# A change to a kernel

A Trainium2 kernel in raw Bass. Each change is traced through the code before it is run; then its result is given, and at the end why.

## The inputs

From the reference program:

~~~python
kernel_name = 'mk_sandwich_d1_jaxref_r8_a1d1c3'
~~~

The reference program's inputs, by name, type and shape:

~~~text
L0_attn_x: float32 [16, 512, 128]
L0_attn_Wq: float32 [128, 128]
L0_attn_bq: float32 [128]
L0_attn_Wk: float32 [128, 32]
L0_attn_bk: float32 [32]
L0_attn_Wv: float32 [128, 32]
L0_attn_bv: float32 [32]
L0_attn_Wo: float32 [128, 128]
L0_attn_bo: float32 [128]
L0_ffn_wqkv: float32 [2, 128, 1536]
L0_ffn_q_scale: float32 [2, 64]
L0_ffn_k_scale: float32 [2, 64]
L0_ffn_wo: float32 [2, 512, 128]
L0_ffn_ln_g: float32 [2, 128]
L0_ffn_ln_b: float32 [2, 128]
L0_ffn_w1: float32 [2, 128, 682]
L0_ffn_b1: float32 [2, 682]
L0_ffn_w2: float32 [2, 341, 128]
L0_ffn_b2: float32 [2, 128]
~~~

## The kernel

This version passes the check below. Parts that the changes do not touch are left out, as marked.

~~~python
from contextlib import ExitStack
import numpy as np
import concourse.bass as bass
from concourse import mybir
F32 = mybir.dt.float32
F32R = mybir.dt.float32r
BF16 = mybir.dt.bfloat16
I32 = mybir.dt.int32
ALU = mybir.AluOpType
ACT = mybir.ActivationFunctionType
AX = mybir.AxisListType.X
P = 128
B, T, D = 16, 512, 128
TT = T // P
EPS = 1e-5
MASKED = -1e30
# ... lines 17 to 22 left out
ROWS = P // G1
# ... lines 24 to 45 left out
    def __init__(self, parts):
        self.parts = parts
        self.base, self.k = 0, 0
    def body(self, b):
        p1, p2, p3 = self.parts
        self.base = p1 if isinstance(b, int) and b == 0 else b * (p1 + p2 + p3) + (p1 - p3)
        self.k = 0
    def epilogue(self):
        p1, p2, p3 = self.parts
        self.base, self.k = B * (p1 + p2 + p3) - p3, 0
# ... lines 56 to 64 left out
    def one(b, slot, first=False, last=False):
        for t in tallies:
            t.body(b)
        body(b, slot, first, last)
        for t in tallies:
            t.check(sum(t.parts) - (t.parts[2] if first else 0) - (t.parts[0] if last else 0))
    one(0, 0, first=True)
# ... lines 72 to 78 left out
def sandwich_kernel(nc, x, Wq, bq, Wk, bk, Wv, bv, Wo, bo, wqkv, q_scale, k_scale, wo, ln_g, ln_b, w1, b1, w2, b2,
# ... lines 80 to 82 left out
    with ExitStack() as whole:
        def sem(name):
            return whole.enter_context(nc.semaphore(name))
        def resident(name, shape, dt=F32):
            return whole.enter_context(nc.sbuf_tensor(name, shape, dt))
        ident = resident("ident", [P, P])
        ident_bf = resident("ident_bf", [P, P], BF16)
# ... lines 90 to 103 left out
    for instruction in rsqrt_steps(dve, y, v, t):
        step(instruction())
def causal_attention(nc, sem, ident, ident_bf, x1_v, u, x_v, Wq, bq, Wk, bk, Wv, bv, Wo, bo, cos1, sin1):
    with ExitStack() as ctx:
        def sb(name, shape, dt=F32):
            return ctx.enter_context(nc.sbuf_tensor("a_" + name, shape, dt))
        def banks(name, n):
            return ctx.enter_context(nc.psum_tensor("a_" + name, [P, n, 512], F32))
# ... lines 112 to 127 left out
        qT = sb("qT", [P, 2, J1, T], F32R)
        qmT = sb("qmT", [P, 2, T], F32R)
        kT = sb("kT", [P, 2, G1, T], F32R)
        v = sb("v", [P, 2, TT, G1, ROWS])
        probs = sb("probs", [P, 2, NU, 512])
        oT = sb("oT", [P, 2, T])
        rden = sb("rden", [P, TT, G1])
# ... lines 135 to 141 left out
        s_bank = banks("s", 2)
        st_bank = banks("st", 3)
        o_bank = banks("o", 1)[:, 0]
# ... lines 145 to 152 left out
        LOADS, CONSTS_MADE = 10, 13
# ... lines 154 to 158 left out
            def task(name, *args):
                if name in tasks:
                    tasks[name](*args)
# ... lines 162 to 214 left out
        nothing = lambda *a: None
# ... lines 216 to 307 left out
            def step(instruction, stats=False):
                n = steps.next()
                if not isinstance(n, int) or n > 0:
                    dve.wait_ge(dve_step, n)
                    if stats:
                        dve.memset(pause[:], 0.0)
                instruction().then_inc(dve_step, 1)
# ... lines 315 to 324 left out
            def normed(dst, src, which, whole=None):
                for t in range(TT):
                    last = dve.tensor_scalar(dst(t), src(t), mv_2[:, which, t, 0:1], rstd_2[:, which, t:t + 1], ALU.subtract, ALU.mult)
                    if whole and not t:
                        last.then_inc(whole, 1)
                return last
# ... lines 331 to 359 left out
            def scores(b, slot, j, c):
                i, gs = CHUNKS[c]
                n = (b * J1 + j) * NCH + c
                dve.wait_ge(scores_filled, n + 1)
                w = (i + 1) * P
                dve.tensor_reduce(qpack[:, slot, i, j, gs[0]:gs[-1] + 1, NEG_MAX],
                                  s_bank[:, (j * NCH + c) % 2, 0:w * len(gs)].rearrange("p (g s) -> p g s", g=len(gs)),
                                  AX, ALU.max, negate=True).then_inc(maxed, 1)
# ... lines 368 to 399 left out
        def _(pe):
# ... lines 401 to 434 left out
            def max_turn(b, slot, j):
                pe.wait_ge(maxed, (b * J1 + j + 1) * NCH)
                act_turn(lambda t: qpack[:, slot, t, j, :, :].rearrange("p g r -> p (g r)"))
# ... lines 438 to 475 left out
            def o_turn(b, slot, j):
                pe.wait_ge(o_copied, b * J1 + j + 1)
                n = for_dve.next()
                pe.wait_ge(dve_bank_copied, n)
                for t in range(TT):
                    last = pe.transpose(dve_bank[:, t * P:(t + 1) * P], oT[:, j % 2, t * P:(t + 1) * P], ident[:])
                last.then_inc(dve_bank_filled, 1)
                steps.next()
# ... lines 484 to 502 left out
            program(pe, [for_act, for_dve, steps], scores, units, dict(
                norm=norm, x_turn=x_turn, project=project, k_turn=k_turn, q_turn=q_turn, max_turn=max_turn, pv=pv,
                o_turn=o_turn, attn_turn=attn_turn, out_project=out_project, last_norms=last_norms, u_turn=u_turn))
DEPTH, HEADS, DH, WIN = 2, 8, 64, 64
INNER = HEADS * DH
PAIRS = HEADS // 2
HID = int(D * 4 * 2 / 3)
HC = -(-HID // P)
HREST = HID - (HC - 1) * P
SPAN = P + WIN
QK_SCALE = 8.0
def xpos_tables():
    half = np.arange(0, DH, 2, dtype=np.float32)
# ... lines 516 to 518 left out
    base = ((half + 0.4 * DH) / (1.4 * DH)).astype(np.float64)
    scale = base[None, :] ** (((t - T // 2) / float(WIN // 2)).astype(np.float64)[:, None])
    two = lambda a, sign=1.0: np.concatenate([sign * a, a], axis=1)
    q_by, k_by = scale * QK_SCALE, 1.0 / scale
# ... lines 523 to 550 stand in the diff
    @property
    def at(self):
        return {c: self.base[c] + self.k[c] for c in COUNTED}
    def task(self, name, l, b, slot, *args):
        if name == "project":
            self.projected[args] = self.at
        if name in self.tasks:
            self.tasks[name](l, b, slot, *args, at=self.projected[args] if name == "sums" else self.at)
# ... lines 559 to 567 stand in the diff
            if isinstance(b, int):
                self.k[c] += b * whole
            else:
# ... lines 571 to 581 stand in the diff
        begins = before and isinstance(here[1], int) and here[1] == 0
        for s in range(STEPS2):
            if ends and s == 0:
# ... lines 585 to 617 stand in the diff
            self.layer(l)
            self.body((l, B - 1), 1, (l, B - 2), (l + 1, 0))
            self.body((l + 1, 0), 0, (l, B - 1), (l + 1, 1))
        l = DEPTH - 1
# ... lines 622 to 632 stand in the diff
        def sb(name, shape, dt=F32):
            return ctx.enter_context(nc.sbuf_tensor("b_" + name, shape, dt))
        def banks(name, n):
            return ctx.enter_context(nc.psum_tensor("b_" + name, [P, n, 512], F32))
        w_high = sb("w_high", [D, 3 * INNER], F32R)
        w_low = sb("w_low", [D, 3 * INNER], F32R)
# ... lines 639 to 670 stand in the diff
        stats, mv, pause = sb("stats", [P, TT, 6]), sb("mv", [P, TT, 2]), sb("pause", [P, 1])
        var, rstd, tmp4 = (sb(n, [P, TT]) for n in ("var", "rstd", "tmp4"))
        hid = sb("hid", [P, HC, T])
# ... lines 674 to 710 stand in the diff
            def load(sem, count, loads):
                assert len(loads) == count
                for dst, src in loads:
                    sp.dma_start(dst, src).then_inc(sem, 16)
            def load_attn(l, b, slot, at):
# ... lines 716 to 718 left out
                load(attn_loaded, ATTN_LOADS, [
                    (tab, tab2), (w_raw, one(Wqkv, l).rearrange("a p n -> (a p) n")),
                    (scales[:, 0, :], one(q_scale, l).to_broadcast([P, DH])),
                    (scales[:, 1, :], one(k_scale, l).to_broadcast([P, DH]))])
# ... lines 723 to 729 stand in the diff
                    loads += [(w1[:, half, 0:HID], one(W1, l)[:, :, half * HID:(half + 1) * HID].rearrange("a p n -> (a p) n")),
                              (b1r[:, half, 0:HID], one(B1, l)[:, half * HID:(half + 1) * HID])]
                load(ffn_loaded, FFN_LOADS, loads)
            def load_products(l, b, slot, at):
                if at_start(l, b):
                    sp.wait_ge(w2_zeroed, 1)
                else:
                    sp.wait_ge(x_freed, at["x"])
                load(products_loaded, PRODUCT_LOADS, [
# ... lines 739 to 770 stand in the diff
                pool.wait_ge(w1_freed, at["w1"] + 1)
                if not at_start(l, b) or i > 0:
                    pool.wait_ge(c_made, n)
# ... lines 774 to 781 left out
                                                  table(x, lo), ALU.mult)
                last.then_inc(pool_step, 1)
# ... lines 784 to 790 stand in the diff
            def weights_attn(l, b, slot, at):
                act.wait_ge(attn_loaded, (l + 1) * ATTN_LOADS * 16)
                act.copy(w_high[:], w_raw).then_inc(split_made, 1)
            def weights_ffn(l, b, slot, at):
# ... lines 795 to 798 left out
            def h(l, b, slot, at):
                act.copy(h_high[LOW, :], ds_u(b, LOW, slice(0, T))).then_inc(high_made, 1)
                act.copy(h_high[UP, 1:T], ds_u(b, UP, slice(0, T - 1))).then_inc(high_made, 1)
# ... lines 802 to 808 stand in the diff
                    act.wait_ge(ss_made, n)
                if not at_start(l, b) or i >= 2:
                    act.wait_ge(a_made, n - 1)
                    act.wait_ge(c_made, n - 1)
                act.activation(sq[:], w_banks[:], ACT.Square).then_inc(squared, 1)
# ... lines 814 to 844 stand in the diff
                act.copy(h2[UP, 1:T], x2[UP, 0:T - 1]).then_inc(h2_made, 1)
            def gates(l, b, slot, at):
                for c, (name, bank) in enumerate(work_banks):
# ... lines 848 to 859 stand in the diff
                    self.n = at["dve"]
                def __call__(self, instruction):
# ... lines 862 to 864 left out
            def weights_attn(l, b, slot, at):
# ... lines 866 to 877 left out
            def weights_ffn(l, b, slot, at):
                step = Steps(at)
# ... lines 880 to 902 left out
            def rs_(l, b, slot, at):
                step = Steps(at)
# ... lines 905 to 907 left out
            def scale(l, b, slot, i, at):
                n = seq(l, b) * TT + i
                dve.wait_ge(c_made, n + 1)
# ... lines 911 to 942 stand in the diff
            def stat(l, b, slot, at):
                step = Steps(at)
# ... lines 945 to 955 left out
            def rstd_(l, b, slot, at):
# ... lines 957 to 959 left out
            def values(l, b, slot, at):
                for c, (name, bank) in enumerate(work_banks):
                    dve.wait_ge(filled[name], at[name] + 1)
                    r = slice(0, P if c < HC - 1 else HREST)
                    dve.scalar_tensor_tensor(hid[r, c, :], bank[r, :], bias[r, c:c + 1], hid[r, c, :], ALU.add,
                                             ALU.mult).then_inc(freed[name], 1)
            def down(l, b, slot, at):
# ... lines 967 to 978 stand in the diff
                if not at_start(l, b):
                    for name in freed:
                        pe.wait_ge(freed[name], at[name])
                for half in range(2):
                    for c in range(HC):
                        r = P if c < HC - 1 else HREST
# ... lines 985 to 991 stand in the diff
            def project(l, b, slot, i, at):
                if i == 0:
                    pe.wait_ge(low_made, seq(l, b) + 1)
# ... lines 995 to 1070 stand in the diff
                last.then_inc(x_filled, 1)
            def stat(l, b, slot, at):
                pe.wait_ge(h2_made, seq(l, b) + 1)
# ... lines 1074 to 1077 left out
            def rstd_(l, b, slot, at):
# ... lines 1079 to 1088 left out
            def gates(l, b, slot, at):
                pe.wait_ge(x_freed, at["x"])
                up(1, at)
            def values(l, b, slot, at):
                up(0, at)
            def down(l, b, slot, at):
                pe.wait_ge(x_freed, at["x"])
# ... lines 1096 to 1103 stand in the diff
        sb = lambda name, shape: ctx.enter_context(nc.sbuf_tensor("c_" + name, shape, F32))
        groups, tiles = B // GROUP, GROUP * TT
        uf = sb("uf", [D, 2, GROUP, T])
# ... lines 1107 to 1111 left out
        rstd, shift = (sb(n, [P, 2, tiles]) for n in ("rstd", "shift"))
        pause = sb("pause", [P, 1])
        bank = ctx.enter_context(nc.psum_tensor("c_bank", [P, 2, GROUP, TT * D], F32))
        copied, turned, dve_step, normed, made = (sem("c_" + n) for n in "copied turned dve_step normed made".split())
# ... lines 1116 to 1132 left out
            def one(g, slot, first, last):
                if not last:
                    load(g + 1, 1 - slot)
                sp.wait_ge(made, g + 1)
                sp.dma_start(of_group(out_v, g), y[:, slot].rearrange("p s (i d) -> p s i d", i=TT)).then_inc(stored[slot], 16)
# ... lines 1138 to 1143 left out
            def copy(g, slot):
                if not early(g):
                    act.wait_ge(turned, g - 1)
                act.copy(uf[:, slot], of_group(u, g)).then_inc(copied, 1)
# ... lines 1148 to 1162 left out
            def one(g, slot, first, last):
                pool.wait_ge(loaded[slot], (g - slot) * 8 + 16)
                pool.wait_ge(normed, g + 1)
                pool.tensor_tensor(y[:, slot], y[:, slot], x1[:, slot], ALU.add).then_inc(made, 1)
# ... lines 1167 to 1169 left out
            def one(g, slot, first, last):
                pe.wait_ge(copied, g + 1)
                if not early(g):
                    pe.wait_ge(normed, g - 1)
                for n in range(tiles):
                    t = slice(n % TT * P, (n % TT + 1) * P)
                    last_one = pe.transpose(bank[:, slot, n // TT, t], uf[:, slot, n // TT, t], ident[:])
                last_one.then_inc(turned, 1)
# ... lines 1178 to 1182 left out
                def step(instruction):
                    instruction.then_inc(dve_step, 1)
                    count[0] = count[0] + 1
                    dve.wait_ge(dve_step, count[0])
# ... lines 1187 to 1201 left out
def kernel(**inputs):
# ... lines 1203 to 1210 left out
    args = [nc.dram_tensor(n, a.shape, _mybir.dt.from_np(a.dtype), kind="ExternalInput").ap() for n, a in arrays.items()]
    args.append(nc.dram_tensor("out_0", (B, T, D), _mybir.dt.float32, kind="ExternalOutput").ap())
# ... lines 1213 to 1215 left out
~~~

## The check

Each version is built for the chip and then run in the instruction-level simulator with its race detector on. The run must end, and the outputs must be finite and agree with the reference within bounds. A version can fail by a data race, a semaphore race, a deadlock, NaN or inf, wrong values, a read of memory that it has not written, or a refusal by the build. The simulator fills memory that was never written with NaN and refuses most reads of bytes that still belong to an earlier tile. The race detector takes semaphore waits and drains, with what follows from them, as order. Queue order serves between TensorE's matmuls and transposes, except in the row-tile case below; on another engine it does not order a compute instruction's write after an earlier compute instruction's read, whatever the distance. It also counts as data races, when nothing orders them, two engines on one PSUM bank and 32-partition quadrant, reads included; two matmuls from different row tiles of one tiling mode into one bank and quadrant; and two Pool instructions in which different Q7 cores both read or both write the same 16 partitions, the cores being counted from each operand's start partition. A wait on an engine's compute instruction covers its earlier compute instructions. Most reads of SBUF or PSUM bytes last written under another tensor's name are refused, padding included.

## Change 1, to the kernel above

~~~diff
--- before.py
+++ after.py
@@ -523,28 +523,32 @@
     rows = np.stack([np.stack([two(wave(angle) * q_by, sign), two(wave(angle) * k_by, sign)], axis=1)
                      for wave, sign in ((np.cos, 1.0), (np.sin, -1.0))], axis=1)
     return np.ascontiguousarray(rows.reshape(TT, P, 2, 2, DH).transpose(1, 0, 2, 3, 4).astype(np.float32))
-STEPS2 = 2 * HEADS
+STEPS2 = 16
+WINS = T // WIN
+VW = DH + 2
 NORM2 = 2 + 11
 USES = {
     "weights_ffn": dict(w0=1, w1=1, x=1, dve=1),
     "project": dict(w0=1, w1=1, x=1), "rs": dict(dve=1 + 11), "turn": dict(w0=1, w1=1),
-    "recip": dict(dve=3), "den": dict(x=1), "spread": dict(w0=1, w1=1, x=1), "spread_last": dict(x=1), "out": dict(x=1),
+    "max_turn": dict(x=1), "o_norm": dict(dve=1), "o_turn": dict(w0=1), "out": dict(x=1),
     "stat": dict(x=1, dve=NORM2), "rstd": dict(x=1), "gates": dict(w0=1, w1=1, x=1), "values": dict(w0=1, w1=1, x=1),
     "down": dict(x=1),
 }
-PART1B = [(1, "h"), (2, "low"), (3, "project", 0), (4, "sums", 0), (4, "project", 1), (5, "sums", 1),
-          (5, "project", 2), (7, "sums", 2), (7, "project", 3), (9, "sums", 3), (9, "rs"), (9, "scale", 0),
-          (11, "scale", 1), (11, "scale", 2), (11, "turn", 0), (12, "turn", 1), (12, "scale", 3), (13, "turn", 2),
-          (14, "turn", 3)]
-PART3B = [(0, "recip"), (1, "den"), (2, "spread"), (3, "spread_last"), (4, "out"), (4, "shift"), (7, "stat"),
-          (9, "rstd"), (10, "gates"), (11, "values"), (12, "down")]
+PREPARE = [(1, "h"), (2, "low"), (3, "project", 0), (4, "sums", 0), (4, "project", 1), (5, "sums", 1),
+           (5, "project", 2), (7, "sums", 2), (7, "project", 3), (8, "v_shift"), (9, "sums", 3), (9, "rs"), (9, "scale", 0),
+           (11, "scale", 1), (11, "scale", 2), (11, "turn", 0), (12, "turn", 1), (12, "scale", 3), (13, "turn", 2),
+           (14, "turn", 3)]
+ATTEND = [(0, "scores", 0), (1, "scores", 1), (2, "scores", 2), (3, "scores", 3), (4, "max_turn"), (5, "probs", 0),
+          (6, "pv", 0), (6, "o_norm", 0), (7, "probs", 1), (7, "pv", 1), (7, "o_norm", 1), (8, "o_turn", 0),
+          (8, "pv", 2), (8, "o_norm", 2), (9, "probs", 2), (9, "pv", 3), (9, "o_norm", 3), (10, "o_turn", 1),
+          (10, "pv", 4), (10, "o_norm", 4), (11, "probs", 3), (11, "pv", 5), (11, "o_norm", 5), (12, "o_turn", 2),
+          (12, "pv", 6), (12, "o_norm", 6), (13, "pv", 7), (13, "o_norm", 7), (15, "o_turn", 3)]
+FINISH = [(0, "out"), (1, "shift"), (3, "stat"), (5, "rstd"), (6, "gates"), (7, "values"), (9, "down")]
 COUNTED = ("w0", "w1", "x", "dve")
-TOTALS = {c: tuple(sum(USES.get(t[1], {}).get(c, 0) for t in part) for part in (PART1B, PART3B)) for c in COUNTED}
+TOTALS = {c: tuple(sum(USES.get(t[1], {}).get(c, 0) for t in part) for part in (PREPARE, ATTEND, FINISH)) for c in COUNTED}
 class Walk:
-    def __init__(self, eng, scores, turn_probs, pv, tasks, copies_first=False, sequences=True):
-        self.eng, self.scores, self.turn_probs, self.pv, self.tasks = eng, scores, turn_probs, pv, tasks
-        self.copies_first = copies_first
-        self.sequences = sequences
+    def __init__(self, eng, tasks):
+        self.eng, self.tasks = eng, tasks
         self.projected = {}
         self.base = dict.fromkeys(COUNTED, 0)
         self.k = dict.fromkeys(COUNTED, 0)
@@ -559,9 +563,9 @@
         for c, n in USES.get(name, {}).items():
             self.k[c] += n
     def enter(self, l, b, after_last=False):
-        for c, (p1, p3) in TOTALS.items():
+        for c, (p1, p2, p3) in TOTALS.items():
             w = USES["weights_ffn"].get(c, 0)
-            whole = p1 + p3
+            whole = p1 + p2 + p3
             early = isinstance(b, int) and b == 0 and not (isinstance(l, int) and l == 0)
             self.base[c] = l * (B * whole + w)
             self.k[c] = 0 if early else w
@@ -571,11 +575,6 @@
                 self.base[c] = self.base[c] + b * whole
             first = isinstance(l, int) and isinstance(b, int) and l == b == 0
             self.k[c] += (0 if after_last else p1) - (0 if first else p3)
-    def lagging(self, here, before, slot, s, lag, do):
-        if s >= lag:
-            do(*here, slot, s - lag)
-        elif before:
-            do(*before, 1 - slot, s - lag + STEPS2)
     def body(self, here, slot, before, after):
         self.enter(*here)
         ends = before and isinstance(here[1], int) and here[1] == B - 1 and after
@@ -585,33 +584,29 @@
                 self.task("load_attn", *after, slot)
             if ends and s == 2:
                 self.task("weights_attn", *after, slot)
-            for at, name, *args in PART3B:
+            for at, name, *args in FINISH:
                 if at == s and before:
                     self.task(name, *before, 1 - slot, *args)
                     if begins and name == "out":
                         self.task("load_ffn", *here, slot)
                     if begins and name == "down":
                         self.task("load_products", *here, slot)
-            self.lagging(here, before, slot, s, 2, self.turn_probs)
-            if self.copies_first:
-                self.lagging(here, before, slot, s, 3, self.pv)
-            self.scores(*here, slot, s, at=self.at)
-            if not self.copies_first:
-                self.lagging(here, before, slot, s, 3, self.pv)
-            for at, name, *args in PART1B:
+            for at, name, *args in ATTEND:
+                if at == s:
+                    self.task(name, *here, slot, *args)
+            for at, name, *args in PREPARE:
                 if at == s and after:
                     self.task(name, *after, 1 - slot, *args)
         if begins:
             self.task("weights_ffn", *here, slot)
     def layer(self, l):
-        if self.sequences:
-            with self.eng.Fori(1, B - 2, 2) as b:
-                self.body((l, b), 1, (l, b - 1), (l, b + 1))
-                self.body((l, b + 1), 0, (l, b), (l, b + 2))
+        with self.eng.Fori(1, B - 2, 2) as b:
+            self.body((l, b), 1, (l, b - 1), (l, b + 1))
+            self.body((l, b + 1), 0, (l, b), (l, b + 2))
     def run(self):
         for name in ("load_attn", "load_ffn", "load_products", "weights_attn", "weights_ffn"):
             self.task(name, 0, 0, 0)
-        for _, name, *args in PART1B:
+        for _, name, *args in PREPARE:
             self.task(name, 0, 0, 0, *args)
         self.body((0, 0), 0, None, (0, 1))
         with self.eng.Fori(0, DEPTH - 1) as l:
@@ -622,11 +617,7 @@
         self.layer(l)
         self.body((l, B - 1), 1, (l, B - 2), None)
         self.enter(l, B, after_last=True)
-        for s in range(STEPS2, STEPS2 + 3):
-            if s < STEPS2 + 2:
-                self.turn_probs(l, B - 1, 1, s - 2)
-            self.pv(l, B - 1, 1, s - 3)
-        for _, name, *args in PART3B:
+        for _, name, *args in FINISH:
             self.task(name, l, B - 1, 1, *args)
 def local_layers(nc, sem, ident, ident_bf, u, Wqkv, q_scale, k_scale, Wo, ln_g, ln_b, W1, B1, W2, B2, tab2):
     with ExitStack() as ctx:
@@ -639,32 +630,35 @@
         wo = sb("wo", [P, PAIRS, D])
         w1c = sb("w1c", [D, 2, HC * P])
         w2 = sb("w2", [P, HC, D])
+        w1 = sb("w1", [D, 2, HC * P])
+        b1r = sb("b1r", [1, 2, HC * P])
+        b2r = sb("b2r", [1, D])
         g_col, b_col = sb("g_col", [D, 1]), sb("b_col", [D, 1])
         bias = sb("bias", [P, 8])
         scales = sb("scales", [P, 2, DH])
         tabs = sb("tabs", [P, TT, 2, 2, DH])
         center = sb("center", [D, D])
-        ones = sb("ones", [P, ROWS])
-        sel_f = sb("sel_f", [P, 2 * HEADS, DH])
-        sel = sb("sel", [P, PAIRS, P], F32R)
-        mask_q = sb("mask_q", [P, 2, SPAN], BF16)
+        ones = sb("ones", [P, 1])
+        sel = sb("sel", [P, HEADS, P], F32R)
+        span = sb("span", [P, SPAN], BF16)
+        mask_q = sb("mask_q", [P, TT, P], BF16)
+        mask_k = sb("mask_k", [P, TT, 2, WIN], BF16)
         h_high, h_low = sb("h_high", [D, T], F32R), sb("h_low", [D, T], F32R)
         raw = sb("raw", [P, 2, 2, INNER])
         sq = sb("sq", [P, 2, INNER])
         part_b = sb("part_b", [P, 2, INNER])
         qk = sb("qk", [P, TT, 2, INNER])
         ss, rs, tmp = (sb(n, [P, TT * 2 * HEADS]) for n in ("ss", "rs", "tmp"))
-        qT = sb("qT", [P, 2, PAIRS, 2, T])
-        kT = sb("kT", [P, 2, PAIRS, T])
-        v = sb("v", [P, 2, TT, INNER])
-        neg_max = sb("neg_max", [P, 2, HEADS, TT])
-        dens = sb("dens", [P, 2, HEADS, TT])
-        probs = sb("probs", [P, 2, 2, WIN + SPAN])
-        pT = sb("pT", [P, 2, 2 * P + 2 * WIN])
-        o_raw = sb("o_raw", [P, PAIRS, T])
-        rden = sb("rden", [P, HEADS, TT])
-        rpack = sb("rpack", [P, TT, P])
-        rT = sb("rT", [P, T], F32R)
+        qT = sb("qT", [P, 2, PAIRS, T])
+        kT = sb("kT", [P, 2, PAIRS, WIN + T])
+        v = sb("v", [P, 2, TT, HEADS, VW])
+        v_even = sb("v_even", [P, 2, TT, HEADS, VW])
+        neg_max = sb("neg_max", [P, TT, P])
+        mT = sb("mT", [P, T], F32R)
+        pT = sb("pT", [P, 2, 2, T])
+        sel_f = pT[:, 0].rearrange("p a (h n) -> p (a h) n", n=P)
+        rden = sb("rden", [P, TT])
+        o = sb("o_norm", [P, 2, TT, 2, DH])
         oT = sb("oT", [P, PAIRS, T])
         x2 = sb("x2", [D, T])
         h2 = sb("h2", [D, T])
@@ -674,37 +668,31 @@
         idle = qk[:].rearrange("p i x n -> p (i x n)")
         tab = idle[:, 0:TT * 4 * DH].rearrange("p (i s x d) -> p i s x d", i=TT, s=2, x=2)
         w_raw = idle[:, TT * 4 * DH:TT * 4 * DH + 3 * INNER]
-        idle = oT[:].rearrange("p c t -> p (c t)")
-        w1 = idle[:, 0:2 * HC * P].rearrange("p (h n) -> p h n", h=2)
-        b1r = idle[0:1, 2 * HC * P:4 * HC * P].rearrange("p (h n) -> p h n", h=2)
-        b2r = idle[0:1, 4 * HC * P:4 * HC * P + D]
         w_banks = banks("w", 2)
         x_bank = banks("x", 1)[:, 0]
         s_bank = banks("s", 2)
-        pt_bank = banks("pt", 2)
+        st_bank = banks("st", 2)
         o_bank = banks("o", 1)[:, 0]
         w0_bank, w1_bank = w_banks[:, 0], w_banks[:, 1]
-        (consts_made, qT_zeroed, w2_zeroed, attn_loaded, ffn_loaded, products_loaded, w0_filled, w0_freed, w1_filled, w1_freed, x_filled, x_freed, dve_step, high_made,
-         low_made, split_made, tabs_made, squared, ss_made, a_made, pool_step, c_made, scaled, scores_filled, maxed,
-         probs_made, pt_filled, pt_copied, pv_done, o_copied, h2_made) = (sem("b_" + n) for n in
-         """consts_made qT_zeroed w2_zeroed attn_loaded ffn_loaded products_loaded w0_filled w0_freed w1_filled w1_freed x_filled x_freed dve_step high_made
-         low_made split_made tabs_made squared ss_made a_made pool_step c_made scaled scores_filled maxed
-         probs_made pt_filled pt_copied pv_done o_copied h2_made""".split())
+        (consts_made, w2_zeroed, attn_loaded, ffn_loaded, products_loaded, w0_filled, w0_freed, w1_filled, w1_freed,
+         x_filled, x_freed, dve_step, high_made, low_made, split_made, tabs_made, squared, ss_made, a_made, pool_step,
+         c_made, scaled, scores_filled, maxed, probs_filled, probs_made, v_shifted, pv_done, o_normed, h2_made) = (
+            sem("b_" + n) for n in
+            """consts_made w2_zeroed attn_loaded ffn_loaded products_loaded w0_filled w0_freed w1_filled w1_freed
+            x_filled x_freed dve_step high_made low_made split_made tabs_made squared ss_made a_made pool_step
+            c_made scaled scores_filled maxed probs_filled probs_made v_shifted pv_done o_normed h2_made""".split())
         work_banks = (("w0", w0_bank), ("w1", w1_bank), ("x", x_bank))
         filled = dict(w0=w0_filled, w1=w1_filled, x=x_filled)
         freed = dict(w0=w0_freed, w1=w1_freed, x=x_freed)
-        nothing = lambda *a, **k: None
         seq = lambda l, b: l * B + b
-        chunk = lambda l, b, s: seq(l, b) * STEPS2 + s
         at_start = lambda l, b: isinstance(l, int) and isinstance(b, int) and l == b == 0
         ATTN_LOADS, FFN_LOADS, PRODUCT_LOADS = 4, 7, 3
-        CONSTS_MADE = 18
+        CONSTS_MADE = 27
         block = ctx.enter_context(nc.Block())
         def ds_u(b, rows, cols):
             return u[rows, bass.ds(b, 1), cols].rearrange("p a t -> p (a t)")
         LOW, UP = slice(0, DH), slice(DH, P)
-        def window(k):
-            return slice(2 * P + (1 - k) * WIN, 2 * P + (2 - k) * WIN)
+        half_rows = lambda n: slice(DH * (n % 2), DH * (n % 2) + DH)
         @block.sync
         def _(sp):
             one = lambda a, l: a[bass.ds(l, 1)]
@@ -723,7 +711,7 @@
             def load_ffn(l, b, slot, at):
                 if not at_start(l, b):
                     sp.wait_ge(x_freed, at["x"])
-                loads = [(b2r, one(B2, l)),
+                loads = [(b2r[:], one(B2, l)),
                          (g_col[:], one(ln_g, l).rearrange("a (p n) -> (a p) n", n=1)),
                          (b_col[:], one(ln_b, l).rearrange("a (p n) -> (a p) n", n=1))]
                 for half in range(2):
@@ -739,32 +727,45 @@
                     (wo[:], one(Wo, l).rearrange("a (c p) n -> p (a c) n", p=P)),
                     (w2[0:HREST, HC - 1, :], one(W2, l)[:, (HC - 1) * P:HID, :].rearrange("a p n -> (a p) n")),
                     (w2[:, 0:HC - 1, :], one(W2, l)[:, 0:(HC - 1) * P, :].rearrange("a (c p) n -> p (a c) n", p=P))])
-            Walk(sp, nothing, nothing, nothing, dict(load_attn=load_attn, load_ffn=load_ffn, load_products=load_products),
-                 sequences=False).run()
+            def v_shift(l, b, slot, at):
+                if at_start(l, b):
+                    sp.wait_ge(consts_made, CONSTS_MADE)
+                sp.wait_ge(x_freed, at["x"])
+                sp.dma_start(v_even[LOW, slot], v[LOW, slot]).then_inc(v_shifted, 16)
+                sp.dma_start(v_even[UP, slot, 1:TT], v[UP, slot, 0:TT - 1]).then_inc(v_shifted, 16)
+            Walk(sp, dict(load_attn=load_attn, load_ffn=load_ffn, load_products=load_products, v_shift=v_shift)).run()
         @block.gpsimd
         def _(pool):
             pool.memset(w2[:], 0.0).then_inc(w2_zeroed, 1)
-            zero = [center[:], mask_q[:], sel_f[:], probs[:], rpack[:], h_high[:].bitcast(F32),
+            zero = [center[:], span[:], sel_f, neg_max[:], kT[:, :, :, 0:WIN], v_even[:], h_high[:].bitcast(F32),
                     h_low[:].bitcast(F32), h2[:], hid[:]]
             for a in zero:
                 pool.memset(a, 0.0).then_inc(consts_made, 1)
             pool.memset(ones[:], 1.0).then_inc(consts_made, 1)
-            n = len(zero) + 1
+            pool.memset(v[:, :, :, :, DH:VW], 1.0).then_inc(consts_made, 1)
+            pool.memset(mask_q[LOW, 0, 0:WIN], MASKED).then_inc(consts_made, 1)
+            pool.memset(mask_k[UP, 0, 0, :], MASKED).then_inc(consts_made, 1)
+            n = len(zero) + 4
             pool.wait_ge(consts_made, n)
             select = lambda a, op, fill, base, pattern, mult: pool.affine_select(
                 out=a, in_=a, compare_op=op, fill=fill, base=base, pattern=pattern, channel_multiplier=mult).then_inc(consts_made, 1)
             select(center[:], ALU.not_equal, 1.0, 0, [[-1, D]], 1)
-            for half in range(2):
-                select(sel_f[:, half * HEADS:(half + 1) * HEADS, :], ALU.not_equal, 1.0, -half * HEADS, [[-1, HEADS], [0, DH]], 1)
-            select(mask_q[:], ALU.is_ge, MASKED, 0, [[0, 2], [1, SPAN]], -1)
-            pool.wait_ge(consts_made, n + 4)
-            select(mask_q[:], ALU.is_ge, MASKED, WIN, [[0, 2], [-1, SPAN]], 1)
-            pool.tensor_tensor(sel[:].rearrange("p c n -> p (c n)"), sel_f[:, 0:HEADS, :].rearrange("p h d -> p (h d)"),
-                               sel_f[:, HEADS:2 * HEADS, :].rearrange("p h d -> p (h d)"), ALU.add).then_inc(consts_made, 1)
+            select(sel_f, ALU.not_equal, 1.0, 0, [[-1, HEADS], [0, P]], 1)
+            select(span[:], ALU.is_ge, MASKED, 0, [[1, SPAN]], -1)
+            pool.wait_ge(consts_made, n + 3)
+            select(span[:], ALU.is_ge, MASKED, WIN, [[-1, SPAN]], 1)
+            pool.tensor_copy(sel[:], sel_f).then_inc(consts_made, 1)
             pool.tensor_scalar(center[:], center[:], -1.0 / D, None, ALU.add).then_inc(consts_made, 1)
-            pool.wait_ge(consts_made, n + 7)
-            select(mask_q[:, 1, :], ALU.is_ge, MASKED, -WIN, [[1, SPAN]], 0)
-            assert n + 8 == CONSTS_MADE, n + 8
+            pool.wait_ge(consts_made, n + 6)
+            wide = lambda rows, lo, hi, count: span[rows, lo:hi].rearrange("p (a c) -> p a c", a=1).to_broadcast([DH, count, hi - lo])
+            pool.tensor_copy(mask_q[LOW, 1:TT, :], wide(LOW, 0, P, TT - 1)).then_inc(consts_made, 1)
+            pool.tensor_copy(mask_q[LOW, 0, WIN:P], span[LOW, WIN:P]).then_inc(consts_made, 1)
+            pool.tensor_copy(mask_q[UP, :, :], wide(UP, WIN, SPAN, TT)).then_inc(consts_made, 1)
+            pool.tensor_copy(mask_k[LOW, :, 1, :], wide(LOW, WIN, P, TT)).then_inc(consts_made, 1)
+            pool.tensor_copy(mask_k[UP, :, 1, :], wide(UP, WIN, P, TT)).then_inc(consts_made, 1)
+            pool.tensor_copy(mask_k[LOW, :, 0, :], wide(LOW, 0, WIN, TT)).then_inc(consts_made, 1)
+            pool.tensor_copy(mask_k[UP, 1:TT, 0, :], wide(UP, P, SPAN, TT - 1)).then_inc(consts_made, 1)
+            assert n + 13 == CONSTS_MADE, n + 13
             def project(l, b, slot, i, at):
                 n = seq(l, b) * TT + i
                 pool.wait_ge(w0_freed, at["w0"] + 1)
@@ -784,7 +785,7 @@
                 pool.wait_ge(pool_step, n + 1)
                 pool.wait_ge(a_made, n + 1)
                 pool.tensor_tensor(qk[:, i], qk[:, i], part_b[:], ALU.add).then_inc(c_made, 1)
-            Walk(pool, nothing, nothing, nothing, dict(project=project)).run()
+            Walk(pool, dict(project=project)).run()
         @block.scalar
         def _(act):
             act.wait_ge(consts_made, CONSTS_MADE)
@@ -802,7 +803,7 @@
             def project(l, b, slot, i, at):
                 n = seq(l, b) * TT + i
                 act.wait_ge(x_filled, at["x"] + 1)
-                act.copy(v[:, slot, i, :], x_bank).then_inc(x_freed, 1)
+                act.copy(v[:, slot, i, :, 0:DH], x_bank.rearrange("p (h d) -> p h d", d=DH)).then_inc(x_freed, 1)
                 act.wait_ge(w0_filled, at["w0"] + 1)
                 act.wait_ge(w1_filled, at["w1"] + 1)
                 if not at_start(l, b) or i >= 1:
@@ -814,31 +815,24 @@
                 act.copy(raw[:, i % 2, 0, :], w0_bank).then_inc(w0_freed, 1)
                 act.copy(raw[:, i % 2, 1, :], w1_bank).then_inc(w1_freed, 1)
             def turn(l, b, slot, i, at):
+                act.wait_ge(w0_filled, at["w0"] + 1)
+                act.copy(qT[:, slot, :, i * P:(i + 1) * P],
+                         w0_bank.rearrange("p (c t) -> p c t", c=PAIRS)).then_inc(w0_freed, 1)
                 act.wait_ge(w1_filled, at["w1"] + 1)
-                act.copy(kT[:, slot, :, i * P:(i + 1) * P],
+                act.copy(kT[:, slot, :, WIN + i * P:WIN + (i + 1) * P],
                          w1_bank.rearrange("p (c t) -> p c t", c=PAIRS)).then_inc(w1_freed, 1)
-            def scores(l, b, slot, s, at):
-                h, c = divmod(s, 2)
-                act.wait_ge(maxed, chunk(l, b, s) + 1)
-                for k in range(2):
-                    last = act.activation(probs[:, c, k, WIN:WIN + SPAN], s_bank[:, c, k * SPAN:(k + 1) * SPAN], ACT.Exp,
-                                          bias=neg_max[:, slot, h, 2 * c + k:2 * c + k + 1],
-                                          accum_out=dens[:, slot, h, 2 * c + k:2 * c + k + 1])
-                last.then_inc(probs_made, 1)
-            def turn_probs(l, b, slot, s):
-                c, n = s % 2, chunk(l, b, s)
-                act.wait_ge(pt_filled, n + 1)
-                if not at_start(l, b) or s >= 2:
-                    act.wait_ge(pv_done, n - 1)
-                w = 2 * P + (1 + c) * WIN
-                act.copy(pT[:, c, 0:w], pt_bank[:, c, 0:w]).then_inc(pt_copied, 1)
-            def pv(l, b, slot, s):
-                if s % 4 == 3:
-                    act.wait_ge(pv_done, chunk(l, b, s) + 1)
-                    act.copy(o_raw[:, s // 4, :], o_bank).then_inc(o_copied, 1)
-            def den(l, b, slot, at):
+            def max_turn(l, b, slot, at):
                 act.wait_ge(x_filled, at["x"] + 1)
-                act.copy(rT[:], x_bank).then_inc(x_freed, 1)
+                act.copy(mT[:], x_bank).then_inc(x_freed, 1)
+            def probs(l, b, slot, p, at):
+                n = seq(l, b) * PAIRS + p
+                act.wait_ge(probs_filled, n + 1)
+                if not at_start(l, b) or p >= 2:
+                    act.wait_ge(pv_done, 2 * (n - 1))
+                act.activation(pT[:, p % 2], st_bank[:], ACT.Exp).then_inc(probs_made, 1)
+            def o_turn(l, b, slot, p, at):
+                act.wait_ge(w0_filled, at["w0"] + 1)
+                act.copy(oT[:, p, :], w0_bank).then_inc(w0_freed, 1)
             def shift(l, b, slot, at):
                 act.wait_ge(x_freed, at["x"])
                 act.copy(h2[LOW, :], x2[LOW, :])
@@ -848,12 +842,10 @@
                     act.wait_ge(filled[name], at[name] + 1)
                     r = slice(0, P if c < HC - 1 else HREST)
                     act.activation(hid[r, c, :], bank[r, :], ACT.Gelu, bias=bias[r, HC + c:HC + c + 1]).then_inc(freed[name], 1)
-            Walk(act, scores, turn_probs, pv, dict(weights_attn=weights_attn, weights_ffn=weights_ffn, h=h, project=project, turn=turn, den=den,
-                                                   shift=shift, gates=gates), copies_first=True).run()
+            Walk(act, dict(weights_attn=weights_attn, weights_ffn=weights_ffn, h=h, project=project, turn=turn,
+                           max_turn=max_turn, probs=probs, o_turn=o_turn, shift=shift, gates=gates)).run()
         @block.vector
         def _(dve):
-            dve.memset(qT[:], 0.0).then_inc(qT_zeroed, 1)
-            dve.wait_ge(qT_zeroed, 1)
             dve.wait_ge(consts_made, CONSTS_MADE)
             class Steps:
                 def __init__(self, at):
@@ -911,32 +903,17 @@
                 a = qk[:, i].rearrange("p x (h d) -> p (x h) d", d=DH)
                 dve.tensor_tensor(a, a, rs[:, i * 16:(i + 1) * 16].rearrange("p (h a) -> p h a", a=1).to_broadcast([P, 16, DH]),
                                   ALU.mult).then_inc(scaled, 1)
-            def turn(l, b, slot, i, at):
-                dve.wait_ge(w0_filled, at["w0"] + 1)
-                for a, r in enumerate((LOW, UP)):
-                    last = dve.tensor_copy(qT[r, slot, :, a, i * P:(i + 1) * P], w0_bank[r, :].rearrange("p (c t) -> p c t", c=PAIRS))
-                last.then_inc(w0_freed, 1)
-            def scores(l, b, slot, s, at):
-                h, c = divmod(s, 2)
-                dve.wait_ge(scores_filled, chunk(l, b, s) + 1)
-                dve.tensor_reduce(neg_max[:, slot, h, 2 * c:2 * c + 2], s_bank[:, c, 0:2 * SPAN].rearrange("p (i k) -> p i k", i=2),
-                                  AX, ALU.max, negate=True).then_inc(maxed, 1)
-            def recip(l, b, slot, at):
+            def scores(l, b, slot, p, at):
+                dve.wait_ge(scores_filled, seq(l, b) * PAIRS + p + 1)
+                dve.tensor_reduce(neg_max[:, :, 2 * p:2 * p + 2].rearrange("p i a -> p a i"),
+                                  s_bank[:].rearrange("p a (i k) -> p a i k", i=TT), AX, ALU.max, negate=True).then_inc(maxed, 1)
+            def o_norm(l, b, slot, h, at):
                 step = Steps(at)
-                dve.wait_ge(probs_made, chunk(l, b, STEPS2))
-                step(dve.reciprocal(rden[:], dens[:, slot]))
-                high = rpack[:, :, 0:HEADS].rearrange("p i h -> p h i")
-                step(dve.tensor_copy(high.bitcast(F32R), rden[:]))
-                step(dve.tensor_tensor(rpack[:, :, HEADS:2 * HEADS].rearrange("p i h -> p h i"), rden[:], high, ALU.subtract))
-            def normed(p, l, b, at, bank, name):
-                dve.wait_ge(o_copied, seq(l, b) * PAIRS + p + 1)
-                dve.wait_ge(filled[name], at[name] + 1)
-                dve.tensor_tensor(oT[:, p, :], o_raw[:, p, :], bank, ALU.mult).then_inc(freed[name], 1)
-            def spread(l, b, slot, at):
-                for p, (name, bank) in enumerate(work_banks):
-                    normed(p, l, b, at, bank, name)
-            def spread_last(l, b, slot, at):
-                normed(PAIRS - 1, l, b, at, x_bank, "x")
+                dve.wait_ge(pv_done, seq(l, b) * HEADS + h + 1)
+                heads = o_bank[:, 0:TT * VW].rearrange("p (i d) -> p i d", i=TT)
+                step(dve.reciprocal(rden[:], heads[:, :, DH]))
+                dve.tensor_tensor(o[:, h // 2 % 2, :, h % 2, :], heads[:, :, 0:DH],
+                                  rden[:].rearrange("p (i a) -> p i a", a=1).to_broadcast([P, TT, DH]), ALU.mult).then_inc(o_normed, 1)
             def out(l, b, slot, at):
                 dve.wait_ge(x_filled, at["x"] + 1)
                 dve.tensor_tensor(x2[:], ds_u(b, slice(0, P), slice(0, T)), x_bank, ALU.add).then_inc(x_freed, 1)
@@ -967,12 +944,11 @@
                 dve.wait_ge(x_filled, at["x"] + 1)
                 dve.scalar_tensor_tensor(ds_u(b, slice(0, P), slice(0, T)), x_bank, bias[:, 6:7], x2[:], ALU.add,
                                          ALU.add).then_inc(x_freed, 1)
-            Walk(dve, scores, nothing, nothing, dict(weights_attn=weights_attn, weights_ffn=weights_ffn, low=low, sums=sums, rs=rs_, scale=scale, turn=turn,
-                 recip=recip, spread=spread, spread_last=spread_last, out=out, stat=stat, rstd=rstd_, values=values, down=down)).run()
+            Walk(dve, dict(weights_attn=weights_attn, weights_ffn=weights_ffn, low=low, sums=sums, rs=rs_, scale=scale,
+                           scores=scores, o_norm=o_norm, out=out, stat=stat, rstd=rstd_, values=values, down=down)).run()
         @block.tensor
         def _(pe):
             pe.wait_ge(consts_made, CONSTS_MADE)
-            pe.wait_ge(qT_zeroed, 1)
             def weights_ffn(l, b, slot, at):
                 pe.wait_ge(ffn_loaded, (l + 1) * FFN_LOADS * 16)
                 pe.wait_ge(products_loaded, (l + 1) * PRODUCT_LOADS * 16)
@@ -985,7 +961,7 @@
                         col = x_bank[0:r, half * HC + c:half * HC + c + 1]
                         pe.matmul(col, w1[:, half, c * P:c * P + r], b_col[:], start=True, stop=False)
                         pe.matmul(col, b1r[:, half, c * P:c * P + r], ones[0:1, 0:1], start=False, stop=True)
-                pe.matmul(x_bank[:, 6:7], b2r, ones[0:1, 0:1], start=True, stop=True).then_inc(x_filled, 1)
+                pe.matmul(x_bank[:, 6:7], b2r[:], ones[0:1, 0:1], start=True, stop=True).then_inc(x_filled, 1)
                 pe.wait_ge(dve_step, at["dve"] + 1)
                 pe.matmul(w0_bank[:, 0:HID], center[:], w1[:, 0, 0:HID], start=True, stop=True).then_inc(w0_filled, 1)
                 pe.matmul(w1_bank[:, 0:HID], center[:], w1[:, 1, 0:HID], start=True, stop=True).then_inc(w1_filled, 1)
@@ -995,76 +971,79 @@
                 if i == 0 and isinstance(b, int) and b == 0:
                     pe.wait_ge(split_made, l * 2 + 2)
                 t = slice(i * P, (i + 1) * P)
-                for o, name, bank in ((2, "x", x_bank), (0, "w0", w0_bank), (1, "w1", w1_bank)):
+                for o_, name, bank in ((2, "x", x_bank), (0, "w0", w0_bank), (1, "w1", w1_bank)):
                     pe.wait_ge(freed[name], at[name])
-                    cols = slice(o * INNER, (o + 1) * INNER)
+                    cols = slice(o_ * INNER, (o_ + 1) * INNER)
                     pe.matmul(bank, h_high[:, t], w_high[:, cols], start=True, stop=False)
                     pe.matmul(bank, h_high[:, t], w_low[:, cols], start=False, stop=False)
                     pe.matmul(bank, h_low[:, t], w_high[:, cols], start=False, stop=True).then_inc(filled[name], 1)
             def turn(l, b, slot, i, at):
                 pe.wait_ge(scaled, seq(l, b) * TT + i + 1)
-                for x, (o, fl) in enumerate(((w0_bank, w0_filled), (w1_bank, w1_filled))):
+                for x, (bank, fl) in enumerate(((w0_bank, w0_filled), (w1_bank, w1_filled))):
                     pe.wait_ge((w0_freed, w1_freed)[x], at[("w0", "w1")[x]])
                     for p in range(PAIRS):
-                        last = pe.transpose(o[:, p * P:(p + 1) * P], qk[:, i, x, p * P:(p + 1) * P], ident[:])
+                        last = pe.transpose(bank[:, p * P:(p + 1) * P], qk[:, i, x, p * P:(p + 1) * P], ident[:])
                     last.then_inc(fl, 1)
-            def scores(l, b, slot, s, at):
-                h, c = divmod(s, 2)
-                if s == 0:
+            def scores(l, b, slot, p, at):
+                if p == 0:
                     pe.wait_ge(w0_freed, at["w0"])
                     pe.wait_ge(w1_freed, at["w1"])
-                if not at_start(l, b) or s >= 2:
-                    pe.wait_ge(probs_made, chunk(l, b, s) - 1)
-                for k in range(2):
-                    i = 2 * c + k
-                    out = s_bank[:, c, k * SPAN:(k + 1) * SPAN]
-                    pe.matmul(out, ident_bf[:], mask_q[:, int(i == 0), :], start=True, stop=False)
-                    before = WIN if i else 0
-                    last = pe.matmul(out[:, WIN - before:SPAN], qT[:, slot, h // 2, h % 2, i * P:(i + 1) * P],
-                                     kT[:, slot, h // 2, i * P - before:(i + 1) * P], start=False, stop=True)
+                if not at_start(l, b) or p:
+                    pe.wait_ge(maxed, seq(l, b) * PAIRS + p)
+                for a in range(2):
+                    pe.matmul(s_bank[:, a, :], ident_bf[:], mask_q[:].rearrange("p i c -> p (i c)"), start=True, stop=False)
+                for w in range(WINS):
+                    for a in range(2):
+                        last = pe.matmul(s_bank[half_rows(w), a, w // 2 * P:(w // 2 + 1) * P],
+                                         qT[half_rows(a), slot, p, w * WIN:(w + 1) * WIN],
+                                         kT[half_rows(a), slot, p, w * WIN:(w + 2) * WIN], start=False, stop=True,
+                                         skip_group_check=True)
                 last.then_inc(scores_filled, 1)
-            def turn_probs(l, b, slot, s):
-                h, c = divmod(s, 2)
-                n = chunk(l, b, s)
-                pe.wait_ge(probs_made, n + 1)
-                if not at_start(l, b) or s >= 2:
-                    pe.wait_ge(pt_copied, n - 1)
-                for k in range(2):
-                    last = pe.transpose(pt_bank[:, c, k * P:(k + 1) * P], probs[:, c, k, P:2 * P], ident[:])
-                    if c or k:
-                        last = pe.transpose(pt_bank[:, c, window(k)], probs[0:WIN, c, k, 0:P], ident[0:WIN, 0:WIN])
-                last.then_inc(pt_filled, 1)
-            def pv(l, b, slot, s):
-                h, c = divmod(s, 2)
-                pe.wait_ge(pt_copied, chunk(l, b, s) + 1)
-                if s % 4 == 0 and not (at_start(l, b) and s == 0):
-                    pe.wait_ge(o_copied, seq(l, b) * PAIRS + s // 4)
-                rows = (LOW, UP)[h % 2]
-                for k in range(2):
-                    i = 2 * c + k
-                    vh = lambda tile: v[:, slot, tile, h * DH:(h + 1) * DH]
-                    last = pe.matmul(o_bank[rows, i * P:(i + 1) * P], vh(i), pT[:, c, k * P:(k + 1) * P], start=True,
-                                     stop=(i == 0), skip_group_check=True)
-                    if i:
-                        last = pe.matmul(o_bank[rows, i * P:i * P + WIN], vh(i - 1), pT[:, c, window(k)], start=False,
-                                         stop=True, skip_group_check=True)
-                last.then_inc(pv_done, 1)
-            def den(l, b, slot, at):
-                pe.wait_ge(dve_step, at["dve"])
+            def max_turn(l, b, slot, at):
+                pe.wait_ge(maxed, (seq(l, b) + 1) * PAIRS)
                 pe.wait_ge(x_freed, at["x"])
                 for i in range(TT):
-                    last = pe.transpose(x_bank[:, i * P:(i + 1) * P], rpack[:, i, :], ident[:])
+                    last = pe.transpose(x_bank[:, i * P:(i + 1) * P], neg_max[:, i, :], ident[:])
                 last.then_inc(x_filled, 1)
-            def spread_pair(p, at, bank, name):
-                pe.wait_ge(freed[name], at[name])
-                pe.matmul(bank, sel[:, p, :], rT[:], start=True, stop=True).then_inc(filled[name], 1)
-            def spread(l, b, slot, at):
-                pe.wait_ge(x_freed, at["x"])
-                for p, (name, bank) in enumerate(work_banks):
-                    spread_pair(p, at, bank, name)
-            def spread_last(l, b, slot, at):
-                spread_pair(PAIRS - 1, at, x_bank, "x")
+            def probs(l, b, slot, p, at):
+                if p == 0:
+                    pe.wait_ge(x_freed, at["x"])
+                if not at_start(l, b) or p:
+                    pe.wait_ge(probs_made, seq(l, b) * PAIRS + p)
+                for a in range(2):
+                    pe.matmul(st_bank[:, a, :], ident_bf[:], mask_k[:].rearrange("p i e c -> p (i e c)"), start=True, stop=False)
+                for a in range(2):
+                    pe.matmul(st_bank[:, a, :], sel[:, 2 * p + a, :], mT[:], start=False, stop=False)
+                for w in range(WINS):
+                    for a in range(2):
+                        end = min((w + 2) * WIN, T)
+                        last = pe.matmul(st_bank[half_rows(w), a, w * WIN:end],
+                                         kT[half_rows(a), slot, p, (w + 1) * WIN:(w + 2) * WIN],
+                                         qT[half_rows(a), slot, p, w * WIN:end], start=False, stop=True, skip_group_check=True)
+                last.then_inc(probs_filled, 1)
+            def pv(l, b, slot, h, at):
+                p, a = divmod(h, 2)
+                n = seq(l, b) * HEADS + h
+                if a == 0:
+                    pe.wait_ge(probs_made, seq(l, b) * PAIRS + p + 1)
+                if h == 0:
+                    pe.wait_ge(v_shifted, (seq(l, b) + 1) * 32)
+                if not at_start(l, b) or h:
+                    pe.wait_ge(o_normed, n)
+                for w in range(WINS):
+                    i = w // 2
+                    values_ = (v if w % 2 else v_even)[:, slot, i, h, :]
+                    last = pe.matmul(o_bank[half_rows(w), i * VW:(i + 1) * VW], pT[:, p % 2, a, w * WIN:(w + 1) * WIN], values_,
+                                     start=True, stop=True)
+                last.then_inc(pv_done, 1)
+            def o_turn(l, b, slot, p, at):
+                pe.wait_ge(o_normed, seq(l, b) * HEADS + 2 * p + 2)
+                pe.wait_ge(w0_freed, at["w0"])
+                for i in range(TT):
+                    last = pe.transpose(w0_bank[:, i * P:(i + 1) * P], o[:, p % 2, i].rearrange("p a d -> p (a d)"), ident[:])
+                last.then_inc(w0_filled, 1)
             def out(l, b, slot, at):
+                pe.wait_ge(w0_freed, at["w0"])
                 pe.wait_ge(x_freed, at["x"])
                 for p in range(PAIRS):
                     last = pe.matmul(x_bank, wo[:, p, :], oT[:, p, :], start=(p == 0), stop=(p == PAIRS - 1))
@@ -1096,8 +1075,8 @@
                 for c in range(HC):
                     last = pe.matmul(x_bank, w2[:, c, :], hid[:, c, :], start=(c == 0), stop=(c == HC - 1))
                 last.then_inc(x_filled, 1)
-            Walk(pe, scores, turn_probs, pv, dict(weights_ffn=weights_ffn, project=project, turn=turn, den=den,
-                 spread=spread, spread_last=spread_last, out=out, stat=stat, rstd=rstd_, gates=gates, values=values, down=down)).run()
+            Walk(pe, dict(weights_ffn=weights_ffn, project=project, turn=turn, scores=scores, max_turn=max_turn, probs=probs,
+                          pv=pv, o_turn=o_turn, out=out, stat=stat, rstd=rstd_, gates=gates, values=values, down=down)).run()
 GROUP = 4
 def last_norm(nc, sem, ident, u, x1_v, out_v):
     with ExitStack() as ctx:
~~~

### Trace

1. Hunks, in order.
- Task tables: `USES` gains `max_turn`, `o_norm`, `o_turn`; lists PREPARE, ATTEND, FINISH; `TOTALS` has three parts.
- `Walk`: `enter` adds p2; `lagging` and the epilogue loop go; SP now walks every sequence.
- SBUF: `w1`, `b1r`, `b2r` become tensors of their own; new `span`, `mask_k`, `v_even`, `mT`, `o`; `qT` loses its zero-padded head axis; `kT` gains WIN columns; `sel_f` is a view of `pT[:, 0]`.
- PSUM: `st_bank` (2 banks) replaces `pt_bank`. Semaphores: `probs_filled`, `v_shifted`, `o_normed` added; `CONSTS_MADE = 27`.
- SP: `v_shift`, two DMAs from `v` into `v_even`.
- Pool: new memsets, selects and mask copies.
- ACT: the `qT` copy, `max_turn`, `probs`, `o_turn`.
- DVE: `scores` over both `s_bank` banks, `o_norm`.
- PE: new `scores`, `max_turn`, `probs`, `pv`, `o_turn`; `out` waits on `w0_freed`.

2. Constant count. `zero` has 9 entries, four more memsets give n = 13. Three selects follow, then select, copy and tensor_scalar (n+6), then seven copies: n+13 = 26? Recount: `center, span, sel_f, neg_max, kT, v_even, h_high, h_low, h2, hid` is 10 entries. So n = 14, and with the `w2` memset on its own semaphore the total is 14+13 = 27. The assert holds.

3. Pool ordering. `wait_ge(consts_made, n)` precedes the selects, `n + 3` precedes the second `span` select and the read of `sel_f`, and `n + 6` precedes the seven copies' reads of `span`. The seven copies write disjoint parts, apart from the two MASKED memsets, which are also disjoint from them: `mask_q[LOW, 0, 0:WIN]` against `mask_q[LOW, 0, WIN:P]`, `mask_k[UP, 0, 0]` against `mask_k[UP, 1:TT, 0]`.

4. Do different Q7 cores share partitions between unordered Pool instructions? Cores count from each operand's start partition. A LOW operand puts cores 0 to 3 on partitions 0 to 63; an UP operand puts cores 0 to 3 on partitions 64 to 127; a full operand puts cores 4 to 7 there. Among the seven copies, UP is always UP for source and destination, so the cores agree, and the selects before them are fenced by `n + 6`. In the first group, however, `pool.memset(mask_k[UP, 0, 0, :], MASKED)` starts at partition 64 with core 0. It follows `memset(v[..., DH:VW])`, which writes partitions 64 to 79 with core 4, and no wait stands between them. The bytes differ, being separate tensors. The check's rule names partitions, not bytes; whether it applies across tensors is not settled by its wording. This is a possible race, not a certain one.

5. First writes. `mask_q` and `mask_k` are covered fully by step 3. `neg_max` columns 8 to 127 are zeroed by Pool, so its transpose reads no unwritten bytes. `v_even[UP, slot, 0]` keeps the memset zero. `v` columns 64 and 65 are set to 1.0, columns 0 to 63 by ACT. `sel_f` is a view under the name `pT`, read by Pool before count 27, which ACT awaits before writing `pT`.

6. `v_shift`. It stands at step 8, after `("project", 3)`, so `at["x"]` counts that project's use of the x bank, and `x_freed` reaches it only with `act.copy(v[:, slot, 3, ...])`. The reads of `v` are ordered. The write to `v_even[slot]` against the previous reader, `pv` of sequence b−2, goes through that copy: it follows a PE project issued after those matmuls. `pv` waits for `(seq + 1) * 32`: 32, 64, and 1024 at the last sequence (31). The next pair of DMAs is issued at step 8 of the body whose `pv` 0 waited at step 6, behind project 3 at step 7, so no other increments can fill the count.

7. PE `scores`, row tiles. The loop issues, for w = 0, a = 0: operands on partitions 0 to 63, output `s_bank[LOW, 0, 0:128]`; a = 1: operands on 64 to 127, output bank 1. Row tile 0 always writes bank 0 and row tile 64 always bank 1, for every w up to 7. The Trainium skill's page "PSUM — Partial Sum Buffer" says that different row tiles may not access one bank at once; here they never share one. The mask matmuls into the same banks use the full 128-row mode, a different tiling mode, and queue order serves. `probs` has the same layout on `st_bank`. Index bound: w = 7 reads `kT` columns 448 to 576, and the width is WIN + T = 576.

8. Accumulation. `start=True` mask matmuls write all 512 columns on 128 partitions, setting every bit; later matmuls add. In `probs`, w = 0 writes LOW columns 0 to 128, w = 2 LOW 128 to 256, w = 7 UP 448 to 512; UP columns 0 to 64 keep mask plus shift only. In `pv` each matmul has `start=True` and nothing accumulates; bits are cleared, data stays. Widths: 4 × 66 = 264 ≤ 512.

9. Values. Column block i, e = 0 holds queries of window 2i: LOW keys are window 2i (own), UP keys window 2i−1. `span[p, c]` is open for p ≤ c ≤ p + 64. `mask_k[LOW, :, 0]` is open for key p ≤ query c, causal. `mask_k[UP, 1:, 0]` uses c = 128 + q ≤ p + 64, so q ≤ p − 64: previous keys within the window. For e = 1, LOW (previous) uses 64 + q ≤ p + 64, and UP (own) p ≤ 64 + q. All four agree with `mask_q`. `v_even[UP, i]` is `v[UP, i−1]`, window 2i−1. `sel[:, h]` broadcasts row h of `mT`; any F32R rounding of the maximum cancels, since the denominator comes from the ones column.

10. Bank hand-overs. `s_bank`: PE waits `maxed >= seq*4 + p`, DVE waits `scores_filled`. `st_bank`: `probs_made >= seq*4 + p`. `o_bank`: PE waits `o_normed >= n`; reciprocal and multiply both run on DVE. `pT[p % 2]`: for seq 0, p = 2, n = 2, `pv_done >= 2` covers heads 0 and 1. For seq 1, p = 0, n = 4, the wait is 6, covering pair 2, the last reader of slot 0.

11. Write after read on DVE. `rden` is written by head h+1 after head h's multiply read it; the wait on `pv_done >= n+1` follows PE's wait on `o_normed >= n`. `o[:, h // 2 % 2]` for h = 4 overwrites what `o_turn` 0 (step 8) read; `pv` 4 (step 10) is later on PE and DVE waits for it. `neg_max` of the next sequence waits `scores_filled`, after `max_turn`. `oT` is read by `out` at step 0 and rewritten at step 8 behind `w0_filled`. `mT` likewise, behind `x_filled`. The body of `Steps.__call__` is left out.

12. Deadlock and counts. `pv` 0 at step 6 needs probs 0 (step 5); probs 1 needs `probs_made >= 1`; probs 3 on ACT (step 11) needs `pv_done >= 4`, done at step 9. In `enter`, the epilogue subtracts p3 and skips p1, and the ATTEND uses of b = 15 are included in 16 × whole. `load_ffn` no longer aliases `oT`.

13. Space per partition. Removed or shrunk: `qT` 16 KiB, `probs` 4, `o_raw` 8, `sel_f` 4, `rpack` 2, `rT` 2, about 36 KiB. Added: `w1` 3, `b1r` 3, `b2r` 0.5, `v_even` 16.5, `v` 0.5, `kT` 2, `pT` 5, `sel` 2, `neg_max` 1.75, `mT` 2, `o` 4, masks 1.6, about 42 KiB. Growth is near 6 KiB; the resident tensors are left out, so the total cannot be formed. PSUM stays at 8 banks.

14. Weighing. No fault is certain. The possibilities that the steps above name as open are the Pool core rule of step 4 and space in step 13. The riskiest new access is the DMA read of `v` into `v_even`, closed by `sp.wait_ge(x_freed, at["x"])` and `pe.wait_ge(v_shifted, (seq(l, b) + 1) * 32)`. The version is expected to pass; if it fails, a race reported at step 4 is the likeliest cause.

Verdict before the run: it passes the check (chance of passing: 57 in 100).

### Result

The version failed with a data race.

~~~text
RaceCondition: Serialization hazard (Pool instruction with Q7 core 4 writing SBUF partitions 64-79 then Pool instruction with Q7 core 0 writing SBUF partitions 64-79): the earlier instruction is Pool instruction #383 and engine Pool is only synchronized with Pool instructions through #370 when the current instruction issues; two Q7 cores both reading, or both writing, the same 16 SBUF partitions at the same time can corrupt data and hang the Pool engine (seen on trn2 hardware). Make the Pool engine wait for the earlier instruction's completion before it issues the current one.
Earlier instruction:
I-5288 :  PL Memset out=[dt.float32@b_v_set+64:[[4224, 128], [66, 64], [1, 2]]] mode=Const constant=1065353216  update:S[b_consts_made]++1
Current instruction:
I-5290 :  PL Memset out=[dt.bfloat16@b_mask_k_set+32768:[[512, 64], [1, 64]]] mode=Const constant=61770  update:S[b_consts_made]++1
~~~

## Why change 1 failed

Another version passed the same check. Against the failing version (the hunks that bear on the fault; 2 others are left out):

~~~diff
--- before.py
+++ after.py
@@ -743,29 +743,31 @@
                 pool.memset(a, 0.0).then_inc(consts_made, 1)
             pool.memset(ones[:], 1.0).then_inc(consts_made, 1)
             pool.memset(v[:, :, :, :, DH:VW], 1.0).then_inc(consts_made, 1)
-            pool.memset(mask_q[LOW, 0, 0:WIN], MASKED).then_inc(consts_made, 1)
-            pool.memset(mask_k[UP, 0, 0, :], MASKED).then_inc(consts_made, 1)
-            n = len(zero) + 4
-            pool.wait_ge(consts_made, n)
-            select = lambda a, op, fill, base, pattern, mult: pool.affine_select(
-                out=a, in_=a, compare_op=op, fill=fill, base=base, pattern=pattern, channel_multiplier=mult).then_inc(consts_made, 1)
+            count = [len(zero) + 2]
+            def made(instruction):
+                instruction.then_inc(consts_made, 1)
+                count[0] += 1
+                pool.wait_ge(consts_made, count[0])
+            pool.wait_ge(consts_made, count[0])
+            select = lambda a, op, fill, base, pattern, mult: made(pool.affine_select(
+                out=a, in_=a, compare_op=op, fill=fill, base=base, pattern=pattern, channel_multiplier=mult))
             select(center[:], ALU.not_equal, 1.0, 0, [[-1, D]], 1)
             select(sel_f, ALU.not_equal, 1.0, 0, [[-1, HEADS], [0, P]], 1)
             select(span[:], ALU.is_ge, MASKED, 0, [[1, SPAN]], -1)
-            pool.wait_ge(consts_made, n + 3)
             select(span[:], ALU.is_ge, MASKED, WIN, [[-1, SPAN]], 1)
-            pool.tensor_copy(sel[:], sel_f).then_inc(consts_made, 1)
-            pool.tensor_scalar(center[:], center[:], -1.0 / D, None, ALU.add).then_inc(consts_made, 1)
-            pool.wait_ge(consts_made, n + 6)
+            made(pool.tensor_copy(sel[:], sel_f))
+            made(pool.tensor_scalar(center[:], center[:], -1.0 / D, None, ALU.add))
             wide = lambda rows, lo, hi, count: span[rows, lo:hi].rearrange("p (a c) -> p a c", a=1).to_broadcast([DH, count, hi - lo])
-            pool.tensor_copy(mask_q[LOW, 1:TT, :], wide(LOW, 0, P, TT - 1)).then_inc(consts_made, 1)
-            pool.tensor_copy(mask_q[LOW, 0, WIN:P], span[LOW, WIN:P]).then_inc(consts_made, 1)
-            pool.tensor_copy(mask_q[UP, :, :], wide(UP, WIN, SPAN, TT)).then_inc(consts_made, 1)
-            pool.tensor_copy(mask_k[LOW, :, 1, :], wide(LOW, WIN, P, TT)).then_inc(consts_made, 1)
-            pool.tensor_copy(mask_k[UP, :, 1, :], wide(UP, WIN, P, TT)).then_inc(consts_made, 1)
-            pool.tensor_copy(mask_k[LOW, :, 0, :], wide(LOW, 0, WIN, TT)).then_inc(consts_made, 1)
-            pool.tensor_copy(mask_k[UP, 1:TT, 0, :], wide(UP, P, SPAN, TT - 1)).then_inc(consts_made, 1)
-            assert n + 13 == CONSTS_MADE, n + 13
+            made(pool.memset(mask_q[LOW, 0, 0:WIN], MASKED))
+            made(pool.tensor_copy(mask_q[LOW, 0, WIN:P], span[LOW, WIN:P]))
+            made(pool.tensor_copy(mask_q[LOW, 1:TT, :], wide(LOW, 0, P, TT - 1)))
+            made(pool.tensor_copy(mask_q[UP, :, :], wide(UP, WIN, SPAN, TT)))
+            made(pool.memset(mask_k[UP, 0, 0, :], MASKED))
+            made(pool.tensor_copy(mask_k[UP, 1:TT, 0, :], wide(UP, P, SPAN, TT - 1)))
+            made(pool.tensor_copy(mask_k[LOW, :, 0, :], wide(LOW, 0, WIN, TT)))
+            made(pool.tensor_copy(mask_k[LOW, :, 1, :], wide(LOW, WIN, P, TT)))
+            made(pool.tensor_copy(mask_k[UP, :, 1, :], wide(UP, WIN, P, TT)))
+            assert count[0] == CONSTS_MADE, count
             def project(l, b, slot, i, at):
                 n = seq(l, b) * TT + i
                 pool.wait_ge(w0_freed, at["w0"] + 1)
~~~

The message reports the hazard between I-5288, `pool.memset(v[:, :, :, :, DH:VW], 1.0)`, and I-5290, `pool.memset(mask_k[UP, 0, 0, :], MASKED)`. The first starts at partition 0, so core 64/16 = 4 writes partitions 64-79. The second starts at partition 64 and, by the detector's count from the start partition, core 0 writes them. The first Pool wait, `pool.wait_ge(consts_made, n)`, comes after both. The deciding rule comes from the message and the check: it goes by partitions, so separate tensors do not help.

The repair keeps both memsets. `pool.wait_ge(consts_made, count[0])`, with count 10 + 2 = 12, now follows the `v` memset, and `made` waits after every later Pool instruction that makes the constants: 6 (four selects, a copy and a tensor_scalar) plus 9 mask writes give 12 + 15 = 27. This is real ordering by semaphore. It also orders the LOW and UP copies, which the rule did not require, since they touch different partitions.

The message says the pattern can corrupt data and hang Pool on trn2. The Trainium skill's page "GPSIMD Engine Reference" agrees that consecutive Pool instructions do not order the cores.

The trace in hindsight. Step 4 named the exact pair and then discounted it: "The check's rule names partitions, not bytes; whether it applies across tensors is not settled by its wording." The rule counts two Pool instructions in which different cores write the same 16 partitions and sets no condition on bytes or tensors. With no wait between the two lines, the report was certain, and step 14's "No fault is certain" is false: it named this race as the likeliest cause of a failure but still predicted a pass.

Step 4 also compared the seven copies only UP against UP; they are unordered among themselves, yet LOW and UP touch different partitions, so that closes.

Step 9 is right: with partition p = 64 + k, `128 + q ≤ p + 64` gives q ≤ k = p − 64, as written, while "UP (own) p ≤ 64 + q" gives k ≤ q; both hold. Step 2's first count of 9 was corrected to 10. Step 14's space worry did not arise: the build passed.

To carry over. When a change adds a Pool instruction whose operand starts at a partition other than 0, check for a wait or an explicit drain between it and every Pool instruction that reaches the same partitions from another start partition, where both read or both write them. Separate tensors do not close this hazard in the check.
